# Graph attention, a spline layer and three graph-convolution layers over 1250 nodes

A Trainium2 kernel in raw Bass, and a series of changes to it. Each change is traced through the code, then its result is given.

DVE builds one-hot tiles from the edge indices for the edge counts in C16, ten rows of 128 nodes. For each of ten steps DVE masks C16, forms a biased score row in a three-slot ring EX, ACT takes the exponential, and both engines split the normalised weights into fp16 high and low halves in HL, which SP transposes into AT by DMA. PE multiplies the transposed weights with the feature halves hH and hL in five groups of two tiles (attend), and ACT copies the sums out of PSUM into AGG. A spline stage of 24 turns then runs between ACT, DVE and PE through a ring BHL, followed by normalisation and three convolution layers that reuse C16. Engines are ordered only by explicit semaphores, and many buffers share bytes of the zones Z1 to Z5 with buffers of earlier stages.

## The inputs

The reference program's inputs, by name, type and shape:

~~~text
x: float32 [1250, 512]
src: int32 [20000]
dst: int32 [20000]
L0_gnn_W: float32 [512, 512]
L0_gnn_a: float32 [1024, 1]
L0_gnn_base_w: float32 [512, 512]
L0_gnn_spline_w: float32 [512, 512, 8]
L1_gnn_W: float32 [3, 512, 512]
L1_gnn_b: float32 [3, 512]
L1_gnn_gamma: float32 [3, 512]
L1_gnn_beta: float32 [3, 512]
~~~

## The kernel

This version passes the check below. Parts that the changes do not touch are left out, as marked.

~~~python
from contextlib import ExitStack
import concourse.bass as bass
from concourse import mybir
F32 = mybir.dt.float32
F32R = mybir.dt.float32r
F16 = mybir.dt.float16
BF16 = mybir.dt.bfloat16
I32 = mybir.dt.int32
ALU = mybir.AluOpType
ACT = mybir.ActivationFunctionType
AX = mybir.AxisListType.X
P = 128
N = 1250
D = 512
E = 20000
LAYERS = 3
NT = -(-N // P)
NP = NT * P
DC = D // P
NG = 3
G = 418
NGP = NG * G
TAIL = N - (NT - 1) * P
LASTG = N - (NG - 1) * G
STRIP = 4
FINE = 32
KS = 5
WIN = P // FINE
STRIPS = NP // STRIP
THR = STRIPS + 2
VIS = 16
GROUPS = STRIPS // VIS
MOV = NT * STRIP
PER_BANK = VIS // 2
SLOT_SETS = ((0, 4 * VIS), (4 * VIS, STRIPS))
SUB = 16
STEPS = NP // SUB
WIDE = NT * SUB
CHUNKS = KS * P // WIN
EP = CHUNKS * P
NO_NODE = 4096
FAN = 4
BUFS = 3
LOTS = CHUNKS // VIS
SPL = 8
KB = SPL + 1
BLK = DC * D
INV_STEP = 2.5
LEAK = 0.2
BEND = 1 - LEAK
EPS = 1e-5
PAIR = 2
UNITS = KB * DC // PAIR
HALVES = DC // PAIR
TWINS = SPL // 2
TURNS = TWINS * HALVES
RING = 6
EARLY = 2
EXS = 4
YB = 4
SQUARE_BLOCKS = KB
FIRST_TILES = 5
V_STATS = {1: (0, 1), 2: (2,), 5: (5, 6), 6: (7, 8)}
V_DONE = {2: (0, 3), 7: (5, 9)}
S_STATS = {0: 4, 6: 9}
VECTORS_AT = {1: (0, 1), 2: (2, 3)}
VECTORS_OUT, BOUND_AT = 3, 4
BOUND = 1.02
ORDER, ORDER_SUM, ORDER_FLAG = 3, 5, 6
ROOTS_A, ROOTS_B = 2, 8
SCALES_A, SCALES_B = 4, 10
TURN_AT = (5, 6, 8, 9, 11, 12, 14, 15, 16, 17)
COLS = 4
ROW_AT, ST_AT, WA_AT, NORM_AT = 256, 384, 448, 460
ROUND_AT = 2
GROUP_TILES = ((0, 2), (2, 4), (4, 6), (6, 8), (8, 10))
OUT_AFTER = {3: 0, 5: 1, 7: 2}
ROWS_AT = (11, 17)
SCALE_STEP, SQUARES_STEP = 7, 4
AGG_NEEDED = (2, 4, 5)
DEG_AT = 256
SLOTS = 2
ERING = 3
HALF = 2 * P
WEIGHT_SCALE = 4096.0
LATE = 10
LATE_TURN = (1, 2, 2, 3, 3, 4, 5, 6)
XH_FREE = 9
XL_FREE = 14
LN_TILES = ((0, 6), (6, 10))
MEAN_BANKS = (4, 5, 0)
PIECES = [(c, 0, N) for c in range(DC - 1)] + [(DC - 1, g * G, min((g + 1) * G, N)) for g in range(NG)]
VAR_BANKS = (6, 1)
SUM_BANK = (7, 4, 4)
def build(nc, x, xT, src_flat, dst_flat, WT, a_c, wk, gwT, gvec, outT):
    c16_dram = nc.dram_tensor("c16_scratch", (P, NT, NP), F16, kind="Internal").ap()
    dv_dram = nc.dram_tensor("dv_scratch", (NP,), F32, kind="Internal").ap()
    with ExitStack() as ctx:
        def sem(name):
            return ctx.enter_context(nc.semaphore(name))
        base = 16512
        used = {}
        def at(name, col, shape, dt):
            size = 1
            for s in shape:
                size *= s
            size = size * (2 if dt in (F16, BF16) else 4)
            used[name] = (col, col + -(-size // 4))
            return nc.alloc_sbuf_tensor_at(name, [P, *shape], dt, offset=base + 4 * col)
        Z1, Z2, Z3, Z4, Z5 = 0, 12800, 31232, 36352, 50432
        AT = at("AT", Z1, [SLOTS, 2, NT, HALF], F16)
        SHIFTED = at("SHIFTED", Z1 + 5120, [NP], F32)
        OMW = at("OMW", Z1, [2, VIS, WIDE], F16)
# ... lines 114 to 123 left out
        JST = at("JST", Z1 + 4096, [2, D], F16)
        BF = at("BF", Z1 + 4608, [KS, THR], F16)
# ... lines 126 to 129 left out
        XT = at("XT", Z1, [DC, NGP], F32)
        LNS = at("LNS", Z1 + 5024, [NP], F32)
# ... lines 132 to 134 left out
        GWH = at("GWH", Z2, [DC, D], F32R)
        XH = at("XH", Z2 + 2048, [DC, NP], F32R)
        XL = at("XL", Z2 + 7168, [DC, NP], F32R)
        GSQ = at("GSQ", Z2 + 16384, [BLK], F16)
        GSQ1 = at("GSQ1", Z2 + 12288, [BLK], F16)
        GWf = at("GWf", Z4 + 11520, [DC, D], F32)
        GWL = at("GWL", Z2 + 16384, [DC, D], F32R)
        hx = at("hx", Z3, [NT, D], F32)
        EX = at("EX", Z4 + 2560, [ERING, NP], F32)
        MSK = at("MSK", Z4 + 2560, [ERING, 2 * NP], F16)
        HL = at("HL", Z4 + 6400, [2, 2, NP], F16)
        AGG = at("AGG", Z3, [DC, NGP], F32)
        Z = at("Z", Z3, [DC, NGP], F32)
        hH = at("hH", Z4, [NT, D], F16)
        hL = at("hL", Z4 + 11520, [NT, D], F16)
        OR = at("OR", Z4 + 5120, [BUFS, VIS, P], F16)
        OM = at("OM", Z4 + 8192, [BUFS, VIS, MOV], F16)
        jI = at("jI", Z4 + 9160, [STRIPS], I32)
        drise = at("drise", Z4 + 9480, [KS, FINE], F32)
        jrise = at("jrise", Z4 + 9640, [KS, FINE], F32)
        rises = at("rises", Z4 + 9800, [STRIPS], F32)
        rI = at("rI", Z4 + 10120, [STRIPS], I32)
        JSD = at("JSD", Z4 + 8960, [P], F32)
        UC = PAIR * G
        kx = at("kx", Z4, [7, UC], F32)
        kr, ka, kb = kx[:, 0:3, :], kx[:, 3:5, :], kx[:, 5:7, :]
        ks2 = [at("ks0", Z1 + 11424, [UC], F32), at("ks1", Z4 + 5856, [UC], F32)]
        kh2 = at("kh", Z4 + 6696, [2, 2, UC], F16)
        kh = [kh2[:, 0, :, :], kh2[:, 1, :, :]]
        km = at("km", Z4 + 8368, [UC], F16)
        BHL = at("BHL", Z1 + 6400, [RING, 2, PAIR, G], F16)
        sqs = [at("sq0", Z4, [DC, G], F32), at("sq1", Z4 + 1672, [DC, G], F32), at("sq2", Z4 + 5856, [DC, G], F32)]
        lnxs = [at("lnx0", Z4 + 3344, [G], F32), at("lnx1", Z4 + 3768, [G], F32), at("lnx2", Z4 + 7528, [G], F32)]
        lnps = [at("lnp0", Z4 + 4192, [G], F32), at("lnp1", Z4 + 4616, [G], F32), at("lnp2", Z4 + 7952, [G], F32)]
        YH = at("YH", Z4, [NT, D], F16)
        YL = at("YL", Z4 + 2560, [NT, D], F16)
        z5 = [Z5]
        def small(name, shape, dt=F32):
            h = at(name, z5[0], shape, dt)
            z5[0] = -(-used[name][1] // 8) * 8
            return h
        ident = small("ident", [P])
# ... lines 177 to 209 left out
        def later_small(name, shape, dt=F32):
            h = at(name, y5[0], shape, dt)
            y5[0] = -(-used[name][1] // 8) * 8
            return h
# ... lines 214 to 226 left out
        LOW = at("LOW", dvb_at, [NP], F32)
# ... lines 228 to 235 left out
        bank = ctx.enter_context(nc.psum_tensor("bank", [P, 8, 512], F32))
# ... lines 237 to 320 left out
        agg_out = sem("agg_out")
        xpad_set = sem("xpad_set")
        sumsq_set = sem("sumsq_set")
        sumsq_done = sem("sumsq_done")
        wscale_set = sem("wscale_set")
        wk_high = sem("wk_high")
        wk_low = sem("wk_low")
        c16_out = sem("c16_out")
        c16_in = sem("c16_in")
        k_far = sem("k_far")
        k_near = sem("k_near")
        k_clip = sem("k_clip")
        k_sq = sem("k_sq")
# ... lines 334 to 366 left out
        def wk_in(i):
            return wk_odd if i % 2 else wk_even
        def wk_count(i):
            return 16 * (i // 2 + 1)
        def each(ap, n):
            return bass.AP(ap.tensor, ap.offset, [ap.ap[0], [0, n], ap.ap[1]])
        def rows_of(row, n):
            return bass.AP(row.tensor, row.offset, [row.ap[0], [0, n], [FAN, row.ap[1][1] // FAN], [1, FAN]])
        def fanned(index, n):
            return bass.AP(index.tensor, index.offset, [index.ap[0], index.ap[1], [0, n // FAN], [1, FAN]])
        def down(col):
            return bass.AP(col.tensor, col.offset, [col.ap[0], [0, P]])
        def fours(onehot):
            return onehot.rearrange("p k (a b) -> p k a b", b=FAN)
        def ex(s):
            return EX[:, s % ERING, :]
        def mask_of(s):
            return MSK[:, s % ERING, 0:NP]
        def place(s):
            return s % (2 * SLOTS), 16 * (s // (2 * SLOTS) + 1)
        def turned(s, part):
            return AT[:, s // 2 % SLOTS, part, :, s % 2 * P:(s % 2 + 1) * P]
        def width_of(i):
            t0, t1 = GROUP_TILES[i]
            return min(t1 * P, NGP) - t0 * P
        def columns_of(i, part, j):
            t0 = GROUP_TILES[i][0]
            return AT[:, t0 // 2 % SLOTS, part, j, t0 % 2 * P:t0 % 2 * P + width_of(i)]
        def sums_of(i, k):
            return bank[:, 4 + k, 0:width_of(i)]
        def pair_done(p):
            return DC * (p + 1)
        flat_bank = bank[:, :, :].rearrange("p b c -> p (b c)")
        trow = flat_bank[:, 0:NP]
        def twin(n):
            return n // TURNS, TWINS - 1 - n % TURNS // HALVES, n % HALVES
        def weights(u):
            return WK0[:, u, :, :] if u < 2 else WKh[:, u - 2, :, :]
        def raw_weights(u):
            return WKf[:, u // 2, u % 2 * (BLK // 2):(u % 2 + 1) * (BLK // 2)]
        def ks(i):
            return ks2[i % 2]
        def silu_item(g, h):
            return g * HALVES + h + (2 * TURNS if g == NG - 1 else 0)
        def turn_item(n):
            return 2 * HALVES + n + (HALVES if n >= 2 * TURNS else 0)
        def silu_unit(g, h):
            return g * HALVES + h + (4 * TURNS if g == NG - 1 else 0)
        def turn_unit(n):
            return 2 * HALVES + 2 * n + (HALVES if n >= 2 * TURNS else 0)
        def wide(ap, m):
            return bass.AP(ap.tensor, ap.offset, [ap.ap[0], ap.ap[1], [0, m]])
        block = ctx.enter_context(nc.Block())
        @block.sync
        def _(sp):
# ... lines 422 to 430 left out
            sp.dma_start(hx[:, FIRST_TILES:NT - 1, :], x[FIRST_TILES * P:(NT - 1) * P, :].rearrange("(t p) d -> p t d", p=P)
                         ).then_inc(x_in, 16)
            sp.dma_start(hx[0:TAIL, NT - 1, :], x[(NT - 1) * P:N, :]).then_inc(x_in, 16)
            for i in range(KB):
                if i >= 2:
# ... lines 436 to 439 left out
            for s in range(NT):
                q, _ = place(s)
                if s // 2 >= SLOTS:
                    sp.wait_ge(agg_unit, pair_done(s // 2 - SLOTS))
                sp.wait_ge(att_high, s + 1)
                sp.dma_start(turned(s, 0), HL[:, s % 2, 0, :], transpose=True).then_inc(hi_in[q], 16)
                sp.wait_ge(att_low, s + 1)
                sp.dma_start(turned(s, 1), HL[:, s % 2, 1, :], transpose=True).then_inc(lo_in[q], 16)
                sp.dma_start(c16_dram[:, s, :], C16[:, s, :]).then_inc(c16_out, 16)
            sp.wait_ge(agg_unit, DC * len(GROUP_TILES))
            sp.dma_start(XT[:, :, 0:N], xT.rearrange("(c p) n -> p c n", p=P)).then_inc(xT_in, 16)
            for l in range(LAYERS):
                if l > 0:
                    sp.wait_ge(gw_low, l)
                    sp.wait_ge(gw_squares, l)
                sp.dma_start(GWf[:, :, :], gwT[l].rearrange("(c p) o -> p c o", p=P)).then_inc(gw_in, 16)
                if l == 0:
# ... lines 457 to 461 left out
                    sp.wait_ge(k_used, NG * UNITS + RING)
                    sp.wait_ge(c16_out, 16 * NT)
                    sp.dma_start(C16[:, :, :], c16_dram).then_inc(c16_in, 16)
            for i, (c, n0, n1) in enumerate(PIECES):
                sp.wait_ge(out_set, i + 1)
                sp.dma_start(outT[c * P:(c + 1) * P, n0:n1], Z[:, c, n0:n1]).then_inc(stored, 16)
            sp.wait_ge(stored, 16 * len(PIECES))
        @block.gpsimd
        def _(pool):
            nc.gpsimd.memset(hx[:, NT - 1, :], 0.0).then_inc(pads_set, 1)
            nc.gpsimd.iota(thr[:, :], pattern=[[STRIP, THR]], base=0, channel_multiplier=0,
                           allow_small_or_imprecise_dtypes=True)
# ... lines 474 to 484 left out
                                    pattern=[[-1, P]], channel_multiplier=1)
            pool.drain()
            nc.gpsimd.tensor_copy(ident16[:, :], ident[:, :]).then_inc(consts_set, 1)
            for t in range(NT):
                pool.wait_ge(h_high, t + 1)
                nc.gpsimd.tensor_tensor(hL[:, t, :], hx[:, t, :], hH[:, t, :], ALU.subtract).then_inc(h_low, 1)
            pool.wait_ge(agg_unit, DC * len(GROUP_TILES))
            nc.gpsimd.memset(XT[:, :, N:NGP], 0.0).then_inc(xpad_set, 1)
            nc.gpsimd.memset(LNS[:, NGP:NP], 0.0).then_inc(xpad_set, 1)
            def split_weights(l):
                pool.wait_ge(gw_high, l + 1)
                nc.gpsimd.tensor_tensor(GWL[:, :, :], GWf[:, :, :], GWH[:, :, :].bitcast(F32), ALU.subtract
                                        ).then_inc(gw_low, 1)
            pool.wait_ge(wk_low, 2 * KB)
            pool.wait_ge(gw_squares, 1)
            split_weights(0)
            pool.wait_ge(k_used, (NG - 1) * UNITS + RING + XH_FREE)
            nc.gpsimd.memset(XH[:, :, N:NP].bitcast(F32), 0.0).then_inc(xpads_zero, 1)
            pool.wait_ge(k_used, (NG - 1) * UNITS + RING + XL_FREE)
            nc.gpsimd.memset(XL[:, :, N:NP].bitcast(F32), 0.0).then_inc(xpads_zero, 1)
            pool.wait_ge(c16_in, 16)
            for t in range(NT):
                d = C16[:, t, t * P:(t + 1) * P]
                nc.gpsimd.tensor_tensor(d, d, ident16[:, :], ALU.add).then_inc(cf_set, 1)
            for l in range(1, LAYERS):
                pool.wait_ge(y_done, NT * l)
                split_weights(l)
        @block.scalar
        def _(act):
# ... lines 514 to 518 left out
            def rows_fanned(i):
                k0, k1 = SLOT_SETS[i]
                act.wait_ge(split_done, i + 1)
                nc.scalar.copy(rwin[:, k0:k1, :], wide(rI[:, k0:k1], FAN)).then_inc(rwin_set, 1)
# ... lines 523 to 546 left out
            def activations(t):
                act.wait_ge(ln_rows, 1 if t < FIRST_TILES else 2)
                nc.scalar.activation(hx[:, t, :], hx[:, t, :], ACT.Relu, bias=lnr[:, 1, t:t + 1],
                                     scale=lnr[:, 0, t:t + 1]).then_inc(h_rows, 1)
            def turned(t):
                act.wait_ge(h_turned, t + 1)
                if t >= 2:
                    act.wait_ge(strow_done, t - 1)
                nc.scalar.copy(hT[:, t % 2, :, :], bank[:, 3, :]).then_inc(h_cols, 1)
            def dots(t):
                act.wait_ge(strow_done, t + 1)
                if t >= 2:
                    act.wait_ge(st_done, t - 1)
                nc.scalar.copy(strow[0:COLS, t % 2, :], bank[0:COLS, 2, ROW_AT:ROW_AT + P]).then_inc(strow_set, 1)
            def columns_out():
                act.wait_ge(st_done, NT)
                nc.scalar.copy(st[:, :, :].rearrange("p t k -> p (t k)"), bank[:, 2, ST_AT:ST_AT + NT * COLS]
                               ).then_inc(st_set, 1)
# ... lines 565 to 573 left out
            def vector_bound():
                act.wait_ge(wa_norm, 1)
                nc.scalar.activation(bnd[:, 0:1], bank[:, 2, NORM_AT:NORM_AT + 1], ACT.Sqrt, bias=tiny[:, 0:1],
                                     scale=BOUND * D).then_inc(bound_in, 1)
# ... lines 578 to 613 left out
            rows_low(2)
            def exponential(s):
                act.wait_ge(bent, s + 1)
                act.wait_ge(exp_bias, s + 1)
                nc.scalar.activation(ex(s), ex(s), ACT.Exp, bias=bex[:, s:s + 1]).then_inc(exps, 1)
            def weight_high(s):
                act.wait_ge(inv_set, s + 1)
                if s >= 2:
                    q, full = place(s - 2)
                    act.wait_ge(hi_in[q], full)
                nc.scalar.mul(HL[:, s % 2, 0, :], ex(s), rden[:, s:s + 1]).then_inc(att_high, 1)
            def aggregated(i, k0, k1):
                t0 = GROUP_TILES[i][0] * P
                for k in range(k0, k1):
                    act.wait_ge(agg_unit, DC * i + k + 1)
                    nc.scalar.mul(AGG[:, k, t0:t0 + width_of(i)], sums_of(i, k), 1.0 / WEIGHT_SCALE).then_inc(agg_out, 1)
            def weights_high(u):
                act.wait_ge(wscale_set, 1)
                if u >= 2:
                    act.wait_ge(wk_low, u - 1)
                nc.scalar.mul(weights(u)[:, 0, :], raw_weights(u), wsc[:, 0:1]).then_inc(wk_high, 1)
            exponential(0)
            exponential(1)
            weight_high(0)
            for s in range(1, NT):
                weight_high(s)
                if s + 1 < NT:
                    exponential(s + 1)
                if s - 1 in OUT_AFTER:
                    aggregated(OUT_AFTER[s - 1], 2, DC)
                if s in OUT_AFTER:
                    aggregated(OUT_AFTER[s], 0, 2)
            aggregated(3, 0, DC)
            nc.scalar.activation(mv[:, 1, 0:1], tiny[:, 0:1], ACT.Silu)
            def agg_half(g, h):
                return AGG[:, PAIR * h:PAIR * h + PAIR, g * G:(g + 1) * G]
            def as_half(ap):
                return ap.rearrange("p (c n) -> p c n", c=PAIR)
            def middle(n):
                g, j, h = twin(n)
                if n >= 3:
                    act.wait_ge(k_cube, n - 2)
                nc.scalar.activation(as_half(kr[:, n % 3, :]), agg_half(g, h), ACT.Abs, bias=cen[:, j:j + 1],
                                     scale=INV_STEP).then_inc(k_far, 1)
            def nearest(n):
                act.wait_ge(k_far, n + 1)
                nc.scalar.activation(kr[:, n % 3, :], kr[:, n % 3, :], ACT.Abs, bias=cen[:, 4:5]).then_inc(k_near, 1)
            def clipped(n):
                act.wait_ge(k_near, n + 1)
                if n >= 2:
                    act.wait_ge(k_cube, n - 1)
                nc.scalar.activation(ka[:, n % 2, :], kr[:, n % 3, :], ACT.Relu, bias=cen[:, 5:6], scale=-1.0)
                nc.scalar.activation(kr[:, n % 3, :], kr[:, n % 3, :], ACT.Relu, bias=cen[:, 6:7], scale=-1.0
                                     ).then_inc(k_clip, 1)
            def scratch_free(i):
                if i >= 2:
                    act.wait_ge(k_low, i - 1)
            def squares_of(n, i):
                act.wait_ge(k_clip, n + 1)
                scratch_free(i)
                nc.scalar.activation(ks(i)[:, :], ka[:, n % 2, :], ACT.Square, scale=(1.0 / 6.0) ** 0.5)
                if n >= 2:
                    act.wait_ge(k_val, n - 1)
                nc.scalar.activation(kb[:, n % 2, :], kr[:, n % 3, :], ACT.Square, scale=(4.0 / 6.0) ** 0.5
                                     ).then_inc(k_sq, 1)
            def silu_of(g, h):
                act.wait_ge(agg_out, DC * AGG_NEEDED[g])
                scratch_free(silu_item(g, h))
                nc.scalar.activation(as_half(ks(silu_item(g, h))[:, :]), agg_half(g, h), ACT.Silu).then_inc(k_silu, 1)
            def silu_high(g, h):
                act.wait_ge(k_silu, g * HALVES + h + 1)
                act.wait_ge(k_used, silu_unit(g, h) + 1)
                nc.scalar.copy(BHL[:, silu_unit(g, h) % RING, 0, :, :], as_half(ks(silu_item(g, h))[:, :])
                               ).then_inc(k_high, 1)
            def turn_high(n):
                act.wait_ge(k_val, n + 1)
                if n >= 2:
                    act.wait_ge(k_lower, n - 1)
                nc.scalar.copy(kh[n % 2][:, 0, :], ks(turn_item(n))[:, :]).then_inc(k_high, 1)
            act.wait_ge(c16_out, 16 * NT)
            act.wait_ge(att_low, NT)
            q, full = place(NT - 1)
            act.wait_ge(lo_in[q], full)
            silu_of(0, 0)
            silu_of(0, 1)
            silu_high(0, 0)
            silu_high(0, 1)
            for u in range(4):
                weights_high(u)
            silu_of(1, 0)
            silu_of(1, 1)
            silu_high(1, 0)
            silu_high(1, 1)
            for u in range(4, LATE):
                weights_high(u)
            aggregated(4, 0, DC)
            middle(0)
            nearest(0)
            clipped(0)
            for n in range(NG * TURNS):
                i = turn_item(n)
                if n == 2 * TURNS:
                    silu_of(2, 0)
                    turn_high(n - 1)
                    silu_of(2, 1)
                    silu_high(2, 0)
                if n == 1:
                    turn_high(0)
                squares_of(n, i)
                if n == 0:
                    middle(1)
                    nearest(1)
                if n + 1 < NG * TURNS:
                    clipped(n + 1)
                if n + 2 < NG * TURNS:
                    middle(n + 2)
                if n == 2 * TURNS:
                    silu_high(2, 1)
# ... lines 732 to 739 left out
            def gw_squared(l, out):
                act.wait_ge(gw_in, 16 * (l + 1))
                nc.scalar.activation(out[:, :], GWf[:, :, :].rearrange("p c o -> p (c o)"), ACT.Square,
                                     accum_out=gsx[:, l, 0:1]).then_inc(gw_squares, 1)
            def width(g):
                return min((g + 1) * G, N) - g * G
            def high_part(g):
                act.wait_ge(ln_dev, g + 1)
                y = slice(g * G, g * G + width(g))
                nc.scalar.activation(XH[:, :, y], AGG[:, :, y], ACT.Relu).then_inc(x_high, 1)
            def squared(g):
                act.wait_ge(ln_dev, g + 1)
                nc.scalar.activation(sqs[g][:, :, :], AGG[:, :, g * G:(g + 1) * G], ACT.Square).then_inc(ln_sqr, 1)
            def deviations(i):
                t = slice(*LN_TILES[i])
                act.wait_ge(ln_var, i + 1)
                nc.scalar.activation(rsd[:, t], bank[:, VAR_BANKS[i], 0:t.stop - t.start], ACT.Sqrt, bias=tiny[:, 1:2],
                                     scale=1.0 / D).then_inc(ln_std, 1)
            def feature_high(l, t):
                act.wait_ge(y_done, l * NT + (t + 1))
                if l == 0:
                    act.wait_ge(ln_inv, 1 if t < LN_TILES[0][1] else 2)
                else:
                    act.wait_ge(gw_scale, l + 1)
                nc.scalar.mul(YH[:, t, :], bank[:, YB + t % YB, :], dvl[:, l, t:t + 1]).then_inc(y_high, 1)
            act.wait_ge(deg_read, 1)
            nc.scalar.activation(dvc[:, :], dvc[:, :], ACT.Sqrt, bias=1.0).then_inc(degs_out, 1)
            act.wait_ge(wk_low, 2 * KB)
            gw_squared(0, GSQ)
            act.wait_ge(k_used, (NG - 1) * UNITS + RING + 2 * HALVES)
# ... lines 770 to 807 left out
        def _(dve):
            V = nc.vector
# ... lines 810 to 824 left out
            def flat2(ap):
                return ap.rearrange("p a b -> p (a b)")
# ... lines 827 to 850 left out
            def stationary(buf, index):
                V.tensor_tensor(fours(OR[:, buf, :, :]), rows_of(iota[:, 0:P], VIS), fanned(index, P), ALU.is_equal)
            def moving(buf, index, ready):
                V.tensor_tensor(fours(OM[:, buf, :, :]), rows_of(iota[:, 0:MOV], VIS), fanned(index, MOV), ALU.is_equal
                                ).then_inc(ready, 1)
            def moving_wide(buf, index, ready):
                V.tensor_tensor(fours(OMW[:, buf, :, :]), rows_of(iota[:, :], VIS), fanned(index, WIDE), ALU.is_equal
                                ).then_inc(ready, 1)
            def row_sums(t):
# ... lines 860 to 863 left out
                V.bn_stats(bnx[:, t, :], hx[:, t, :])
            def row_moments(t0, t1):
                dve.drain()
                for t in range(t0, t1):
                    ins = V.bn_aggr(mvx[:, t, :], bnx[:, t, :])
                ins.then_inc(x_stats, 1)
            def row_scales(i, t0, t1, t2):
                dve.wait_ge(ln_rowstd, i + 1)
                V.reciprocal(lnr[:, 0, t0:t2], lnr[:, 0, t0:t2])
                dve.drain()
                V.scalar_tensor_tensor(lnr[:, 1, t0:t1], mvx[:, t0:t1, 0:1].rearrange("p t k -> p (t k)"), -1.0,
                                       lnr[:, 0, t0:t1], ALU.mult, ALU.mult)
                V.tensor_tensor(lnr[:, 1, t1:t2], mv[:, 1, t1:t2], lnr[:, 0, t1:t2], ALU.mult).then_inc(ln_rows, 1)
            def block_squares():
                dve.wait_ge(sq_done, 1)
                V.tensor_tensor_reduce(out=JSD[:, :], in0=ident[:, :], in1=bank[:, 3, 0:P], scale=1.0, scalar=0.0,
                                       op0=ALU.mult, op1=ALU.add, accum_out=wss[:, 0:1]).then_inc(sq_read, 1)
            def order_check():
                V.tensor_tensor(drise[:, :, :], dT[:, :, 1:FINE + 1], dT[:, :, 0:FINE], ALU.subtract)
# ... lines 883 to 888 left out
            def order_flag():
                dve.wait_ge(rises_done, 1)
                V.tensor_tensor(flag[0:1, 2:3], bank[0:1, 0, 0:1], flag[0:1, 1:2], ALU.add)
                dve.drain()
                V.tensor_copy(ctl[0:1, :], flag[0:1, 2:3]).then_inc(ctl_set, 1)
            def rounded(t):
                dve.wait_ge(h_rows, t + 1)
                V.tensor_copy(hH[:, t, :], hx[:, t, :]).then_inc(h_high, 1)
            def bounds():
                dve.wait_ge(bound_in, 1)
                V.tensor_scalar(bnd[:, 1:2], bnd[:, 0:1], LEAK, None, ALU.mult).then_inc(bound_set, 1)
            split(0)
            for n in range(GROUPS):
                if n >= BUFS:
                    dve.wait_ge(sub_counted, n - BUFS + 1)
                if n in (0, 4):
                    dve.wait_ge(rwin_set, 1 if n == 0 else 2)
                    dve.wait_ge(kwin_set, 1 if n == 0 else 2)
                stationary(n % BUFS, rwin[:, n * VIS:(n + 1) * VIS, :])
                moving(n % BUFS, kwin[:, n * VIS:(n + 1) * VIS, :], onehots)
# ... lines 909 to 954 left out
                                  ).then_inc(g_copied, 1)
                dve.wait_ge(g_copied, 1 + STEPS)
            V.memset(junk[:, 0:1], 0.0).then_inc(counts_final, 1)
            def largest(s):
                if s >= ERING:
                    dve.wait_ge(att_low, s - ERING + 1)
                V.tensor_scalar(mask_of(s), C16[:, s, :], 1.0, None, ALU.min).then_inc(mask_set, 1)
                dve.wait_ge(rows_copied, 3)
                dve.wait_ge(mask_set, s + 1)
                V.tensor_tensor_reduce(out=mask_of(s), in0=mask_of(s), in1=SHIFTED[:, :], scale=1.0, scalar=0.0,
                                       op0=ALU.mult, op1=ALU.max, accum_out=mx[:, 0, s:s + 1]).then_inc(masked, 1)
            def bias_column(s):
                t = slice(s, s + 1)
                dve.wait_ge(masked, s + 1)
                V.scalar_tensor_tensor(mx[:, 1, t], mx[:, 0, t], -1.0, near[:, t], ALU.mult, ALU.add)
                V.scalar_tensor_tensor(mx[:, 2, t], mx[:, 0, t], -LEAK, bnd[:, 1:2], ALU.mult, ALU.add)
                dve.drain()
                V.tensor_tensor(bex[:, t], mx[:, 1, t], mx[:, 2, t], ALU.min).then_inc(exp_bias, 1)
            def bent_row(s):
                dve.wait_ge(masked, s + 1)
                V.scalar_tensor_tensor(ex(s), trow, st[:, s, 2:3], LOW[:, :], ALU.add, ALU.max).then_inc(bent, 1)
            def attention(s):
                dve.wait_ge(exps, s + 1)
                V.scalar_tensor_tensor(ex(s), ex(s), 2.0, C16[:, s, :], ALU.min, ALU.mult, accum_out=den[:, s:s + 1]
                                       ).then_inc(att_set, 1)
                dve.wait_ge(att_set, s + 1)
                V.tensor_scalar(den[:, s:s + 1], den[:, s:s + 1], 1e-30, 1.0 / WEIGHT_SCALE, ALU.max, ALU.mult)
                dve.drain()
                V.reciprocal(rden[:, s:s + 1], den[:, s:s + 1]).then_inc(inv_set, 1)
            def attention_low(s):
                dve.wait_ge(att_high, s + 1)
                if s >= 2:
                    q, full = place(s - 2)
                    dve.wait_ge(lo_in[q], full)
                V.scalar_tensor_tensor(HL[:, s % 2, 1, :], ex(s), rden[:, s:s + 1], HL[:, s % 2, 0, :], ALU.mult, ALU.subtract
                                       ).then_inc(att_low, 1)
# ... lines 991 to 994 left out
            def weight_scale():
                dve.wait_ge(sumsq_done, 1)
                V.tensor_scalar(wsc[:, 1:2], bank[:, 3, 0:1], 1e-30, None, ALU.add)
                dve.drain()
                V.tensor_scalar(wsi[:, 0:1], wsc[:, 1:2].bitcast(I32), 23, None, ALU.arith_shift_right)
                dve.drain()
                V.tensor_scalar(wsi[:, 1:2], wsi[:, 0:1], 125, None, ALU.subtract)
                dve.drain()
                V.tensor_scalar(wsi[:, 0:1], wsi[:, 1:2], 1, None, ALU.arith_shift_right)
                dve.drain()
                V.tensor_scalar(wsi[:, 1:2], wsi[:, 0:1], -1, 141, ALU.mult, ALU.add)
                dve.drain()
                V.tensor_scalar(wsc[:, 0:1].bitcast(I32), wsi[:, 1:2], 23, None, ALU.arith_shift_left).then_inc(wscale_set, 1)
                dve.wait_ge(wscale_set, 1)
                V.reciprocal(wsc[:, 1:2], wsc[:, 0:1])
            def weights_low(m):
                dve.wait_ge(wk_high, m + 1)
                V.scalar_tensor_tensor(weights(m)[:, 1, :], raw_weights(m), wsc[:, 0:1], weights(m)[:, 0, :],
                                       ALU.mult, ALU.subtract).then_inc(wk_low, 1)
            def flat(ap):
                return ap.rearrange("p c n -> p (c n)")
            def cube_outer(n, i):
                dve.wait_ge(k_sq, n + 1)
                V.tensor_tensor(ks(i)[:, :], ka[:, n % 2, :], ks(i)[:, :], ALU.mult)
            def cube_inner(n):
                V.tensor_tensor(kb[:, n % 2, :], kr[:, n % 3, :], kb[:, n % 2, :], ALU.mult).then_inc(k_cube, 1)
            def spline(n, i):
                dve.wait_ge(k_cube, n + 1)
                V.tensor_tensor(ks(i)[:, :], ks(i)[:, :], kb[:, n % 2, :], ALU.subtract).then_inc(k_val, 1)
            def above(n):
                g, j, h = twin(n)
                dve.wait_ge(agg_out, DC * AGG_NEEDED[g])
                V.tensor_scalar(km[:, :].rearrange("p (c n) -> p c n", c=PAIR),
                                AGG[:, PAIR * h:PAIR * h + PAIR, g * G:(g + 1) * G], (j - 1.5) / INV_STEP, None,
                                ALU.is_ge).then_inc(k_mask, 1)
            def silu_low(g, h):
                i = silu_item(g, h)
                dve.wait_ge(k_high, i + 1)
                slot = BHL[:, silu_unit(g, h) % RING, :, :, :]
                V.tensor_tensor(flat(slot[:, 1, :, :]), ks(i)[:, :], flat(slot[:, 0, :, :]), ALU.subtract).then_inc(k_low, 1)
            def turn_low(n):
                i = turn_item(n)
                dve.wait_ge(k_high, i + 1)
                V.tensor_tensor(kh[n % 2][:, 1, :], ks(i)[:, :], kh[n % 2][:, 0, :], ALU.subtract).then_inc(k_low, 1)
            def both(u):
                return BHL[:, u % RING, :, :, :].rearrange("p i c n -> p i (c n)")
            def upper(n):
                u = turn_unit(n)
                dve.wait_ge(k_low, turn_item(n) + 1)
                dve.wait_ge(k_mask, n + 1)
                dve.wait_ge(k_used, u + 1)
                mask = bass.AP(km[:, :].tensor, km[:, :].offset, [km[:, :].ap[0], [0, 2], km[:, :].ap[1]])
                V.tensor_tensor(both(u), kh[n % 2], mask, ALU.mult).then_inc(k_upper, 1)
            def lower(n):
                u = turn_unit(n)
                dve.wait_ge(k_upper, n + 1)
                dve.wait_ge(k_used, u + 2)
                V.tensor_tensor(both(u + 1), kh[n % 2], both(u), ALU.subtract).then_inc(k_lower, 1)
            def copied(g):
                dve.wait_ge(k_used, g * UNITS + (UNITS + RING))
# ... lines 1055 to 1060 left out
            V.tensor_scalar(near[:, :], st[:, :, 3:4].rearrange("p t k -> p (t k)"), bnd[:, 0:1], None, ALU.add)
            for s in range(2):
                largest(s)
                bent_row(s)
                bias_column(s)
            attention(0)
            attention(1)
            attention_low(0)
            attention_low(1)
            largest(2)
            bent_row(2)
            bias_column(2)
            largest(3)
            for s in range(2, NT):
                attention(s)
                if s + 1 < NT:
                    if s > 2:
                        largest(s + 1)
                    bent_row(s + 1)
                    bias_column(s + 1)
                attention_low(s)
                if s == SQUARES_STEP:
                    block_squares()
                    dve.wait_ge(degs_done, 1)
                    V.tensor_copy(dvc[:, :], bank[:, 3, DEG_AT:DEG_AT + NT]).then_inc(deg_read, 1)
                    dve.wait_ge(sq_read, 1)
                    V.tensor_copy(wsc[:, 0:1], wss[:, 0:1]).then_inc(sumsq_set, 1)
                if s == SCALE_STEP:
                    weight_scale()
            silu_low(0, 0)
            silu_low(0, 1)
            for u in range(4):
                weights_low(u)
            silu_low(1, 0)
            silu_low(1, 1)
            for u in range(4, LATE):
                weights_low(u)
            def input_bounds():
                dve.wait_ge(gpar_in, 16)
                V.memset(gsx[:, 0, 1:2], 2.0)
                for l in range(1, LAYERS):
                    for k in range(2):
                        q = gpar[:, 1 + k, l, :]
                        V.tensor_tensor_reduce(out=gxj[:, l - 1, k, :], in0=q, in1=q, scale=1.0, scalar=0.0, op0=ALU.mult,
                                               op1=ALU.add, accum_out=gxw[:, l - 1, k:k + 1])
                dve.drain()
                for l in range(1, LAYERS):
                    ins = V.scalar_tensor_tensor(gsx[:, l, 1:2], gxw[:, l - 1, 0:1], float(NGP), gxw[:, l - 1, 1:2],
                                                 ALU.mult, ALU.add)
                ins.then_inc(gx_set, 1)
            for n in range(NG * TURNS):
                i = turn_item(n)
                fresh = n in (0, 2 * TURNS)
                if n == 2 * TURNS:
                    above(n - 1)
                    turn_low(n - 1)
                    upper(n - 1)
                    lower(n - 1)
                    silu_low(2, 0)
                if n >= TURNS and n % TURNS == TURNS // 2:
                    copied(n // TURNS - 1)
                if n == TURNS + 2:
                    input_bounds()
                cube_outer(n, i)
                if not fresh:
                    above(n - 1)
                    turn_low(n - 1)
                elif n:
                    silu_low(2, 1)
                cube_inner(n)
                if not fresh:
                    upper(n - 1)
                spline(n, i)
                if not fresh:
# ... lines 1135 to 1147 left out
            def added(g):
                chunk_sum(lnxs[g][:, :], XT[:, :, g * G:(g + 1) * G], lnps[g], ln_added)
# ... lines 1150 to 1155 left out
            def squares_added(g):
                dve.wait_ge(ln_sqr, g + 1)
                dve.drain()
                chunk_sum(LNS[:, g * G:(g + 1) * G], sqs[g], lnps[g], ln_sqadded)
# ... lines 1160 to 1164 left out
            def inverse(i):
# ... lines 1166 to 1168 left out
                dve.drain()
                V.tensor_tensor(dvl[:, 0, t], dvl[:, 0, t], rsd[:, t], ALU.mult).then_inc(ln_inv, 1)
            def feature_scale(l):
                dve.wait_ge(gw_sums, l + 1)
# ... lines 1173 to 1190 left out
            def feature_low(l, t):
                dve.wait_ge(y_high, l * NT + (t + 1))
                V.scalar_tensor_tensor(YL[:, t, :], bank[:, YB + t % YB, :], dvl[:, l, t:t + 1], YH[:, t, :],
                                       ALU.mult, ALU.subtract).then_inc(y_low, 1)
# ... lines 1195 to 1266 left out
        def _(pe):
# ... lines 1268 to 1302 left out
            def block_squares(i):
                pe.wait_ge(wk_in(i), wk_count(i))
                top = WKf[:, i, :].bitcast(BF16).rearrange("p (n k) -> p n k", k=2)[:, :, 1]
                for q in range(BLK // P):
                    part = top[:, q * P:(q + 1) * P]
                    ins = mm(bank[:, 3, 0:P], part, part, start=(i == 0 and q == 0),
                             stop=(i == SQUARE_BLOCKS - 1 and q == BLK // P - 1))
                if i == SQUARE_BLOCKS - 1:
                    ins.then_inc(sq_done, 1)
            def vector_norm():
                pe.wait_ge(wa_squared, 1)
                mm(bank[:, 2, NORM_AT:NORM_AT + 1], ones[:, :], wsum[:, 0:1], start=True, stop=True).then_inc(wa_norm, 1)
# ... lines 1315 to 1393 left out
            def attend(i, k):
                out = sums_of(i, k)
                t0, t1 = GROUP_TILES[i]
                for s in range(t0, t1):
                    q, full = place(s)
                    pe.wait_ge(hi_in[q], full)
                for j in range(NT):
                    for lhs in (hH, hL):
                        mm(out, lhs[:, j, k * P:(k + 1) * P], columns_of(i, 0, j), start=(j == 0 and lhs is hH), stop=False)
                for s in range(t0, t1):
                    q, full = place(s)
                    pe.wait_ge(lo_in[q], full)
                for j in range(NT):
                    ins = mm(out, hH[:, j, k * P:(k + 1) * P], columns_of(i, 1, j), start=False, stop=(j == NT - 1))
                ins.then_inc(agg_unit, 1)
            pe.wait_ge(h_low, NT)
            for i, (t0, t1) in enumerate(GROUP_TILES):
                for k in range(DC):
                    if i >= 1:
                        pe.wait_ge(agg_out, DC * (i - 1) + k + 1)
                    attend(i, k)
                if i == 2:
                    pe.wait_ge(sumsq_set, 1)
                    mm(bank[:, 3, 0:1], ones[:, :], wsc[:, 0:1], start=True, stop=True).then_inc(sumsq_done, 1)
            def means(g):
                pe.wait_ge(ln_added, g + 1)
                mm(bank[:, MEAN_BANKS[g], 0:G], ones[:, :], lnxs[g][:, :], start=True, stop=True).then_inc(ln_sum, 1)
            def variances(i):
                pe.wait_ge(ln_sqadded, i + 2)
# ... lines 1423 to 1427 left out
            def weight_norm(l):
                pe.wait_ge(gw_squares, l + 1)
                pe.wait_ge(gx_set, 1)
                mm(bank[:, SUM_BANK[l], 0:2], ones[:, :], gsx[:, l, :], start=True, stop=True).then_inc(gw_sums, 1)
# ... lines 1432 to 1441 left out
            def silu_units(g):
                for h in range(HALVES):
                    pe.wait_ge(k_low, silu_item(g, h) + 1)
                    unit(g, h, silu_unit(g, h))
            pe.wait_ge(masked, NT)
            pe.wait_ge(bent, NT)
            pe.wait_ge(wscale_set, 1)
            pe.wait_ge(wk_low, HALVES)
            silu_units(0)
            pe.wait_ge(agg_out, DC * len(GROUP_TILES))
            silu_units(1)
            for g in range(NG):
# ... lines 1454 to 1456 left out
                for t in range(TURNS):
                    n, u = g * TURNS + t, HALVES + 2 * t
                    pe.wait_ge(k_upper, n + 1)
                    if g == 0:
                        pe.wait_ge(wk_low, u + 1)
                    unit(g, u, turn_unit(n))
                    if g == 2 and t == TURNS - 3:
# ... lines 1464 to 1525 left out
_ORDER = ["x", "xT", "src_flat", "dst_flat", "WT", "a_c", "wk", "gwT", "gvec"]
def kernel(**inputs):
# ... lines 1528 to 1552 left out
    aps = [nc.dram_tensor(f"in_{k}", arrays[k].shape, mybir.dt.from_np(arrays[k].dtype), kind="ExternalInput").ap()
           for k in _ORDER]
    out = nc.dram_tensor("outT", (D, N), F32, kind="ExternalOutput").ap()
# ... lines 1556 to 1559 left out
~~~

## The check

Each version is built for the chip and then run in the instruction-level simulator with its race detector on. The run must end, and the outputs must be finite and agree with the reference within bounds. A version can fail by a data race (a PSUM bank conflict among them), a semaphore race, a deadlock, NaN or inf, wrong values, a read of memory that it has not written, or a refusal by the build. The simulator fills memory that was never written with NaN and refuses most reads of bytes that still belong to an earlier tile.

## Change 1, to the kernel above

~~~diff
--- before.py
+++ after.py
@@ -388,7 +388,7 @@
             return AT[:, s // 2 % SLOTS, part, :, s % 2 * P:(s % 2 + 1) * P]
         def width_of(i):
             t0, t1 = GROUP_TILES[i]
-            return min(t1 * P, NGP) - t0 * P
+            return min(t1 * P, N) - t0 * P
         def columns_of(i, part, j):
             t0 = GROUP_TILES[i][0]
             return AT[:, t0 // 2 % SLOTS, part, j, t0 % 2 * P:t0 % 2 * P + width_of(i)]
@@ -633,16 +633,18 @@
                     act.wait_ge(wk_low, u - 1)
                 nc.scalar.mul(weights(u)[:, 0, :], raw_weights(u), wsc[:, 0:1]).then_inc(wk_high, 1)
             exponential(0)
-            exponential(1)
-            weight_high(0)
-            for s in range(1, NT):
-                weight_high(s)
-                if s + 1 < NT:
-                    exponential(s + 1)
+            for s in range(NT):
+                if s == 0:
+                    weight_high(0)
+                    exponential(1)
+                else:
+                    if s + 1 < NT:
+                        exponential(s + 1)
+                    weight_high(s)
+                if s in OUT_AFTER:
+                    aggregated(OUT_AFTER[s], 0, 2)
                 if s - 1 in OUT_AFTER:
                     aggregated(OUT_AFTER[s - 1], 2, DC)
-                if s in OUT_AFTER:
-                    aggregated(OUT_AFTER[s], 0, 2)
             aggregated(3, 0, DC)
             nc.scalar.activation(mv[:, 1, 0:1], tiny[:, 0:1], ACT.Silu)
             def agg_half(g, h):
@@ -1064,21 +1066,18 @@
                 bent_row(s)
                 bias_column(s)
             attention(0)
-            attention(1)
+            largest(2)
             attention_low(0)
-            attention_low(1)
-            largest(2)
             bent_row(2)
             bias_column(2)
-            largest(3)
-            for s in range(2, NT):
+            for s in range(1, NT):
                 attention(s)
-                if s + 1 < NT:
-                    if s > 2:
-                        largest(s + 1)
-                    bent_row(s + 1)
-                    bias_column(s + 1)
+                if s + 2 < NT:
+                    largest(s + 2)
                 attention_low(s)
+                if s + 2 < NT:
+                    bent_row(s + 2)
+                    bias_column(s + 2)
                 if s == SQUARES_STEP:
                     block_squares()
                     dve.wait_ge(degs_done, 1)
~~~

The change stops width_of at N instead of NGP, and reorders the exponential, weight_high and aggregated calls on ACT and the largest, bent_row and bias_column calls on DVE. Two things are to be checked: whether every AGG column up to NGP that silu_of and middle read holds a value written for it, and whether the EX and MSK ring slots are reused only after their last readers.

GROUP_TILES ends with (8, 10), so width_of(4) is now min(1280, 1250) - 1024 = 226, and `nc.scalar.mul(AGG[:, k, t0:t0 + width_of(i)], ...)` stops at column 1249. AGG rows are NGP = 1254 wide, and agg_half(2, h) spans columns 836 to 1253. AGG and hx both start at Z3, 4 * 1254 = 5016 words against 10 * 512 = 5120. Columns 1250 to 1253 of each chunk therefore still hold hx bytes when they are read. The agg_out count does not depend on the width, so no wait notices.

For the ring, largest(s) with s >= 3 waits for att_low >= s - 2, which is attention_low(s - 3). That call waited for att_high, so weight_high(s - 3) has read the row too. Slots are reused only after their last readers.

The ring holds, and the break is in AGG. At n = 14 the turn loop issues middle(16), where twin(16) gives g = 2; its Abs reads `agg_half(g, h)` up to column 1253, and those bytes belong to the earlier tensor hx.

Verdict: it reads memory that it has not written, or goes out of bounds.

Result: the version read memory that it had not written, or went out of bounds.

~~~text
RuntimeError: Attempt to read data for sbuf tensor AGG_84 (id: 41) accessed memory that's potentially conflicting with
  - hx_80 (line 109, 
~~~

## Change 2, to the kernel above

~~~diff
--- before.py
+++ after.py
@@ -76,15 +76,17 @@
 GROUP_TILES = ((0, 2), (2, 4), (4, 6), (6, 8), (8, 10))
 OUT_AFTER = {3: 0, 5: 1, 7: 2}
 ROWS_AT = (11, 17)
-SCALE_STEP, SQUARES_STEP = 7, 4
+OWN_MASKS = 2
+SCALE_STEP, SQUARES_STEP = 6, 4
+WEIGHTS_AT = {7: 0, 8: 1}
 AGG_NEEDED = (2, 4, 5)
 DEG_AT = 256
 SLOTS = 2
 ERING = 3
 HALF = 2 * P
 WEIGHT_SCALE = 4096.0
-LATE = 10
-LATE_TURN = (1, 2, 2, 3, 3, 4, 5, 6)
+LATE = 8
+LATE_TURN = (0, 1, 1, 2, 2, 3, 3, 4, 5, 6)
 XH_FREE = 9
 XL_FREE = 14
 LN_TILES = ((0, 6), (6, 10))
@@ -691,15 +693,14 @@
                     act.wait_ge(k_lower, n - 1)
                 nc.scalar.copy(kh[n % 2][:, 0, :], ks(turn_item(n))[:, :]).then_inc(k_high, 1)
             act.wait_ge(c16_out, 16 * NT)
+            silu_of(0, 0)
             act.wait_ge(att_low, NT)
-            q, full = place(NT - 1)
-            act.wait_ge(lo_in[q], full)
-            silu_of(0, 0)
             silu_of(0, 1)
             silu_high(0, 0)
             silu_high(0, 1)
-            for u in range(4):
-                weights_high(u)
+            aggregated(3, 0, DC)
+            weights_high(2)
+            weights_high(3)
             silu_of(1, 0)
             silu_of(1, 1)
             silu_high(1, 0)
@@ -717,12 +718,7 @@
                     turn_high(n - 1)
                     silu_of(2, 1)
                     silu_high(2, 0)
-                if n == 1:
-                    turn_high(0)
                 squares_of(n, i)
-                if n == 0:
-                    middle(1)
-                    nearest(1)
                 if n + 1 < NG * TURNS:
                     clipped(n + 1)
                 if n + 2 < NG * TURNS:
@@ -894,6 +890,8 @@
             def rounded(t):
                 dve.wait_ge(h_rows, t + 1)
                 V.tensor_copy(hH[:, t, :], hx[:, t, :]).then_inc(h_high, 1)
+                dve.wait_ge(h_high, t + 1)
+                V.tensor_tensor(hL[:, t, :], hx[:, t, :], hH[:, t, :], ALU.subtract).then_inc(h_low, 1)
             def bounds():
                 dve.wait_ge(bound_in, 1)
                 V.tensor_scalar(bnd[:, 1:2], bnd[:, 0:1], LEAK, None, ALU.mult).then_inc(bound_set, 1)
@@ -958,7 +956,8 @@
             def largest(s):
                 if s >= ERING:
                     dve.wait_ge(att_low, s - ERING + 1)
-                V.tensor_scalar(mask_of(s), C16[:, s, :], 1.0, None, ALU.min).then_inc(mask_set, 1)
+                if s < OWN_MASKS:
+                    V.tensor_scalar(mask_of(s), C16[:, s, :], 1.0, None, ALU.min).then_inc(mask_set, 1)
                 dve.wait_ge(rows_copied, 3)
                 dve.wait_ge(mask_set, s + 1)
                 V.tensor_tensor_reduce(out=mask_of(s), in0=mask_of(s), in1=SHIFTED[:, :], scale=1.0, scalar=0.0,
@@ -1087,14 +1086,29 @@
                     V.tensor_copy(wsc[:, 0:1], wss[:, 0:1]).then_inc(sumsq_set, 1)
                 if s == SCALE_STEP:
                     weight_scale()
+            weights_low(0)
+            weights_low(1)
             silu_low(0, 0)
             silu_low(0, 1)
-            for u in range(4):
-                weights_low(u)
+            weights_low(2)
+            weights_low(3)
             silu_low(1, 0)
             silu_low(1, 1)
-            for u in range(4, LATE):
-                weights_low(u)
+            weights_low(4)
+            weights_low(5)
+            cube_outer(0, turn_item(0))
+            cube_inner(0)
+            spline(0, turn_item(0))
+            dve.wait_ge(agg_unit, DC * len(GROUP_TILES))
+            weights_low(6)
+            weights_low(7)
+            above(0)
+            turn_low(0)
+            upper(0)
+            lower(0)
+            for u in range(LATE, 2 * KB):
+                if LATE_TURN[u - LATE] == 0:
+                    weights_low(u)
             def input_bounds():
                 dve.wait_ge(gpar_in, 16)
                 V.memset(gsx[:, 0, 1:2], 2.0)
~~~

The change limits DVE's own mask writes to s < OWN_MASKS, adds the hL subtraction to rounded, and rearranges weight, aggregation and turn 0 calls on ACT and DVE. Two things are to be checked: whether each hL tile has one ordered writer and h_low counts completed tiles, and whether mask_set reaches s + 1 with the mask written for every s in largest.

rounded(t) on DVE writes hH[:, t, :], waits for h_high >= t + 1, then writes hL[:, t, :] with `.then_inc(h_low, 1)`. Pool's loop is untouched: `pool.wait_ge(h_high, t + 1)`, then a subtraction into the same hL[:, t, :], also raising h_low. Both writes start from the same h_high count, and neither engine waits for the other's h_low. Every tile has two unordered writers. h_low also rises by two per tile, so `pe.wait_ge(h_low, NT)`, meant for ten tiles, can pass after five.

OWN_MASKS is 2, so largest(0) and largest(1) write their masks and bring mask_set to 2. For s >= 2 the diff removes both the mask write and the increment and adds neither elsewhere. largest(2) would stop at `dve.wait_ge(mask_set, s + 1)`, wanting 3.

That stop is met second. The DVE queue from largest(0) to the turns holds no rounded call, so rounding stands ahead of it, and the two writes to hL have already collided.

Verdict: it fails with a data race.

Result: the version failed with a data race.

~~~text
RaceCondition: Single-core race (core 0)
WRITE(hL_87) without proper synchronization with prior op WRITE(hL_87) which is DVE instruction #84, but this WRITE is only synchronized with DVE instructions through #83.
Prior Instruction I-1398 : DVE TensorTensor wait:S[h_high]>=1 out=[dt.float16@hL_87_set:[[5120, 128], [1, 512]]] in=[dt.float32@hx_80_set:[[5120, 128], [1, 512]], dt.float16@hH_86_set:[[5120, 128], [1, 512]]] op=AluOpType.subtract  update:S[h_low]++1
Current Instruction I-294 :  PL TensorTensor wait:S[h_high]>=1 out=[dt.float16@hL_87_set:[[5120, 128], [1, 512]]] in=[dt.float32@hx_80_set:[[5120, 128], [1, 512]], dt.float16@hH_86_set:[[5120, 128], [1, 512]]] op=AluOpType.subtract  update:S[h_low]++1
~~~

## Change 3, to the kernel above

~~~diff
--- before.py
+++ after.py
@@ -156,18 +156,18 @@
         rI = at("rI", Z4 + 10120, [STRIPS], I32)
         JSD = at("JSD", Z4 + 8960, [P], F32)
         UC = PAIR * G
-        kx = at("kx", Z4, [7, UC], F32)
+        kx = at("kx", Z4 + 3400, [7, UC], F32)
         kr, ka, kb = kx[:, 0:3, :], kx[:, 3:5, :], kx[:, 5:7, :]
-        ks2 = [at("ks0", Z1 + 11424, [UC], F32), at("ks1", Z4 + 5856, [UC], F32)]
-        kh2 = at("kh", Z4 + 6696, [2, 2, UC], F16)
+        ks2 = [at("ks0", Z1 + 11424, [UC], F32), at("ks1", Z4 + 2560, [UC], F32)]
+        kh2 = at("kh", Z4, [2, 2, UC], F16)
         kh = [kh2[:, 0, :, :], kh2[:, 1, :, :]]
-        km = at("km", Z4 + 8368, [UC], F16)
+        km = at("km", Z4 + 1672, [UC], F16)
         BHL = at("BHL", Z1 + 6400, [RING, 2, PAIR, G], F16)
-        sqs = [at("sq0", Z4, [DC, G], F32), at("sq1", Z4 + 1672, [DC, G], F32), at("sq2", Z4 + 5856, [DC, G], F32)]
-        lnxs = [at("lnx0", Z4 + 3344, [G], F32), at("lnx1", Z4 + 3768, [G], F32), at("lnx2", Z4 + 7528, [G], F32)]
-        lnps = [at("lnp0", Z4 + 4192, [G], F32), at("lnp1", Z4 + 4616, [G], F32), at("lnp2", Z4 + 7952, [G], F32)]
-        YH = at("YH", Z4, [NT, D], F16)
-        YL = at("YL", Z4 + 2560, [NT, D], F16)
+        sqs = [at("sq0", Z4 + 3400, [DC, G], F32), at("sq1", Z4 + 5072, [DC, G], F32), at("sq2", Z4, [DC, G], F32)]
+        lnxs = [at("lnx0", Z4 + 6744, [G], F32), at("lnx1", Z4 + 7168, [G], F32), at("lnx2", Z4 + 1672, [G], F32)]
+        lnps = [at("lnp0", Z4 + 7592, [G], F32), at("lnp1", Z4 + 8016, [G], F32), at("lnp2", Z4 + 2096, [G], F32)]
+        YH = at("YH", Z4 + 3400, [NT, D], F16)
+        YL = at("YL", Z4 + 5960, [NT, D], F16)
         z5 = [Z5]
         def small(name, shape, dt=F32):
             h = at(name, z5[0], shape, dt)
@@ -445,7 +445,8 @@
                 sp.dma_start(turned(s, 0), HL[:, s % 2, 0, :], transpose=True).then_inc(hi_in[q], 16)
                 sp.wait_ge(att_low, s + 1)
                 sp.dma_start(turned(s, 1), HL[:, s % 2, 1, :], transpose=True).then_inc(lo_in[q], 16)
-                sp.dma_start(c16_dram[:, s, :], C16[:, s, :]).then_inc(c16_out, 16)
+                for t in range(2 * s - 2, 2 * s) if 1 <= s <= NT // 2 else ():
+                    sp.dma_start(c16_dram[:, t, :], C16[:, t, :]).then_inc(c16_out, 16)
             sp.wait_ge(agg_unit, DC * len(GROUP_TILES))
             sp.dma_start(XT[:, :, 0:N], xT.rearrange("(c p) n -> p c n", p=P)).then_inc(xT_in, 16)
             for l in range(LAYERS):
~~~

The change moves the spline, normalisation, YH and YL buffers to other columns of Z4, and issues the C16 stores two per step from step 1 to step NT // 2. Two things are to be checked: whether kh, km and kx are written only after the last reads of hH, EX and HL beneath them, and whether each C16 row is final when stored and counted once in c16_out.

kh takes Z4 to Z4 + 1672 and km the next 418 words, inside hH's 2560. ks1 and kx (Z4 + 3400 to Z4 + 9252) lie over EX, 2560 to 6400, and HL, 6400 to 8960. ACT passes `act.wait_ge(att_low, NT)` before any silu_of: attention_low(9) reads EX last and waited for weight_high(9). aggregated(4, 0, DC) then waits for agg_unit up to 20 ahead of middle(0) and turn_high(0). Count 20 ends all reads of hH, and attend(4, k) waited for hi_in and lo_in of steps 8 and 9, the last transposes of both HL slots. DVE writes km in above(0), after cube_outer waited for k_sq, which ACT raises behind aggregated(4, 0, DC).

Steps s = 1 to 5 store rows 2s - 2 and 2s - 1: rows 0 to 9 once, 10 * 16 = 160. Each store follows att_low >= s + 1, and DVE waits for sub_copied to reach GROUPS ahead of every largest, so the rows are final. ACT waits for 160 before silu_of, and SP before reloading C16.

Verdict: it passes the check.

Result: the version passed the check.

## Change 4, on top of change 3

~~~diff
--- before.py
+++ after.py
@@ -76,15 +76,15 @@
 GROUP_TILES = ((0, 2), (2, 4), (4, 6), (6, 8), (8, 10))
 OUT_AFTER = {3: 0, 5: 1, 7: 2}
 ROWS_AT = (11, 17)
-SCALE_STEP, SQUARES_STEP = 7, 4
+SCALE_STEP, SQUARES_STEP = 6, 4
 AGG_NEEDED = (2, 4, 5)
 DEG_AT = 256
 SLOTS = 2
 ERING = 3
 HALF = 2 * P
 WEIGHT_SCALE = 4096.0
-LATE = 10
-LATE_TURN = (1, 2, 2, 3, 3, 4, 5, 6)
+LATE = 8
+LATE_TURN = (0, 1, 1, 2, 2, 3, 3, 4, 5, 6)
 XH_FREE = 9
 XL_FREE = 14
 LN_TILES = ((0, 6), (6, 10))
@@ -445,7 +445,7 @@
                 sp.dma_start(turned(s, 0), HL[:, s % 2, 0, :], transpose=True).then_inc(hi_in[q], 16)
                 sp.wait_ge(att_low, s + 1)
                 sp.dma_start(turned(s, 1), HL[:, s % 2, 1, :], transpose=True).then_inc(lo_in[q], 16)
-                for t in range(2 * s - 2, 2 * s) if 1 <= s <= NT // 2 else ():
+                for t in range(2 * s, min(2 * s + 2, NT)):
                     sp.dma_start(c16_dram[:, t, :], C16[:, t, :]).then_inc(c16_out, 16)
             sp.wait_ge(agg_unit, DC * len(GROUP_TILES))
             sp.dma_start(XT[:, :, 0:N], xT.rearrange("(c p) n -> p c n", p=P)).then_inc(xT_in, 16)
@@ -489,6 +489,11 @@
             for t in range(NT):
                 pool.wait_ge(h_high, t + 1)
                 nc.gpsimd.tensor_tensor(hL[:, t, :], hx[:, t, :], hH[:, t, :], ALU.subtract).then_inc(h_low, 1)
+            pool.wait_ge(wscale_set, 1)
+            for u in range(LATE):
+                if u >= 2:
+                    pool.wait_ge(wk_low, u - 1)
+                nc.gpsimd.tensor_scalar(weights(u)[:, 0, :], raw_weights(u), wsc[:, 0:1], None, ALU.mult).then_inc(wk_high, 1)
             pool.wait_ge(agg_unit, DC * len(GROUP_TILES))
             nc.gpsimd.memset(XT[:, :, N:NGP], 0.0).then_inc(xpad_set, 1)
             nc.gpsimd.memset(LNS[:, NGP:NP], 0.0).then_inc(xpad_set, 1)
@@ -644,7 +649,6 @@
                     aggregated(OUT_AFTER[s - 1], 2, DC)
                 if s in OUT_AFTER:
                     aggregated(OUT_AFTER[s], 0, 2)
-            aggregated(3, 0, DC)
             nc.scalar.activation(mv[:, 1, 0:1], tiny[:, 0:1], ACT.Silu)
             def agg_half(g, h):
                 return AGG[:, PAIR * h:PAIR * h + PAIR, g * G:(g + 1) * G]
@@ -692,38 +696,42 @@
                     act.wait_ge(k_lower, n - 1)
                 nc.scalar.copy(kh[n % 2][:, 0, :], ks(turn_item(n))[:, :]).then_inc(k_high, 1)
             act.wait_ge(c16_out, 16 * NT)
+            silu_of(0, 0)
             act.wait_ge(att_low, NT)
-            q, full = place(NT - 1)
-            act.wait_ge(lo_in[q], full)
-            silu_of(0, 0)
             silu_of(0, 1)
             silu_high(0, 0)
             silu_high(0, 1)
-            for u in range(4):
-                weights_high(u)
+            aggregated(3, 0, DC)
             silu_of(1, 0)
             silu_of(1, 1)
             silu_high(1, 0)
             silu_high(1, 1)
-            for u in range(4, LATE):
-                weights_high(u)
-            aggregated(4, 0, DC)
+            for s in (NT - 2, NT - 1):
+                q, full = place(s)
+                act.wait_ge(hi_in[q], full)
+                act.wait_ge(lo_in[q], full)
             middle(0)
             nearest(0)
             clipped(0)
-            for n in range(NG * TURNS):
+            squares_of(0, turn_item(0))
+            aggregated(4, 0, DC)
+            turn_high(0)
+            middle(1)
+            nearest(1)
+            clipped(1)
+            middle(2)
+            nearest(2)
+            for u in range(LATE, 2 * KB):
+                if LATE_TURN[u - LATE] == 0:
+                    weights_high(u)
+            for n in range(1, NG * TURNS):
                 i = turn_item(n)
                 if n == 2 * TURNS:
                     silu_of(2, 0)
                     turn_high(n - 1)
                     silu_of(2, 1)
                     silu_high(2, 0)
-                if n == 1:
-                    turn_high(0)
                 squares_of(n, i)
-                if n == 0:
-                    middle(1)
-                    nearest(1)
                 if n + 1 < NG * TURNS:
                     clipped(n + 1)
                 if n + 2 < NG * TURNS:
@@ -1088,14 +1096,29 @@
                     V.tensor_copy(wsc[:, 0:1], wss[:, 0:1]).then_inc(sumsq_set, 1)
                 if s == SCALE_STEP:
                     weight_scale()
+            weights_low(0)
+            weights_low(1)
             silu_low(0, 0)
             silu_low(0, 1)
-            for u in range(4):
-                weights_low(u)
+            weights_low(2)
+            weights_low(3)
             silu_low(1, 0)
             silu_low(1, 1)
-            for u in range(4, LATE):
-                weights_low(u)
+            weights_low(4)
+            weights_low(5)
+            cube_outer(0, turn_item(0))
+            cube_inner(0)
+            spline(0, turn_item(0))
+            dve.wait_ge(agg_unit, DC * len(GROUP_TILES))
+            weights_low(6)
+            weights_low(7)
+            above(0)
+            turn_low(0)
+            upper(0)
+            lower(0)
+            for u in range(LATE, 2 * KB):
+                if LATE_TURN[u - LATE] == 0:
+                    weights_low(u)
             def input_bounds():
                 dve.wait_ge(gpar_in, 16)
                 V.memset(gsx[:, 0, 1:2], 2.0)
@@ -1109,9 +1132,9 @@
                     ins = V.scalar_tensor_tensor(gsx[:, l, 1:2], gxw[:, l - 1, 0:1], float(NGP), gxw[:, l - 1, 1:2],
                                                  ALU.mult, ALU.add)
                 ins.then_inc(gx_set, 1)
-            for n in range(NG * TURNS):
+            for n in range(1, NG * TURNS):
                 i = turn_item(n)
-                fresh = n in (0, 2 * TURNS)
+                fresh = n in (1, 2 * TURNS)
                 if n == 2 * TURNS:
                     above(n - 1)
                     turn_low(n - 1)
@@ -1126,7 +1149,7 @@
                 if not fresh:
                     above(n - 1)
                     turn_low(n - 1)
-                elif n:
+                elif n > 1:
                     silu_low(2, 1)
                 cube_inner(n)
                 if not fresh:
@@ -1413,7 +1436,7 @@
                     if i >= 1:
                         pe.wait_ge(agg_out, DC * (i - 1) + k + 1)
                     attend(i, k)
-                if i == 2:
+                if i == 1:
                     pe.wait_ge(sumsq_set, 1)
                     mm(bank[:, 3, 0:1], ones[:, :], wsc[:, 0:1], start=True, stop=True).then_inc(sumsq_done, 1)
             def means(g):
~~~

The change gives Pool the high halves of the first LATE weight units, leaves ACT the later ones, and moves turn 0, scale and C16 store steps earlier and the last aggregation calls later. Two things are to be checked: whether kx, kh and km are written only after the last reads of the hH, EX and HL bytes they overlay, and whether each wk_high count seen by weights_low implies that its own unit is written.

kx spans Z4 + 3400 to Z4 + 9252, over EX and HL but clear of hH, which ends at Z4 + 2560. Before middle(0), ACT has waited for att_low >= 10 and for hi_in and lo_in of steps 8 and 9, the last users of the two HL slots. kh and km do lie over hH: turn_high(0) follows aggregated(4, 0, DC) with agg_unit 20, and above(0) follows DVE's own wait for 20. The overlays hold.

Pool raises wk_high for units 0 to 7, and its unit 7 waits for wk_low >= 6. LATE_TURN[0] is 0, so ACT calls weights_high(8), which waits for wk_low >= 7. That count is weights_low(6), whose wk_high wait needed only Pool's units 0 to 6.

From there Pool's unit 7 and ACT's unit 8 are unordered; ACT's earlier wait for k_val rests on spline(0), before weights_low(6). weights_low(7) waits for wk_high >= 8, which seven counts plus either unit satisfy. If ACT's comes first, DVE reads weights(7)[:, 0, :] before Pool has written it.

Verdict: it fails with a semaphore race.

Result: the version failed with a semaphore race.

~~~text
SemaphoreRace: Activation (I-686) increments semaphore 194:wk_high from 8 to 9 and is not ordered after DVE (I-1810)'s wait for it >= 8, which can be met by Pool (I-327) (incremented it to 8) and also by this update: on hardware the wait may pass after either.
~~~

## Change 5, to the kernel above

~~~diff
--- before.py
+++ after.py
@@ -324,6 +324,7 @@
         sumsq_done = sem("sumsq_done")
         wscale_set = sem("wscale_set")
         wk_high = sem("wk_high")
+        wk_early = sem("wk_early")
         wk_low = sem("wk_low")
         c16_out = sem("c16_out")
         c16_in = sem("c16_in")
@@ -445,7 +446,8 @@
                 sp.dma_start(turned(s, 0), HL[:, s % 2, 0, :], transpose=True).then_inc(hi_in[q], 16)
                 sp.wait_ge(att_low, s + 1)
                 sp.dma_start(turned(s, 1), HL[:, s % 2, 1, :], transpose=True).then_inc(lo_in[q], 16)
-                sp.dma_start(c16_dram[:, s, :], C16[:, s, :]).then_inc(c16_out, 16)
+                for t in range(2 * s, min(2 * s + 2, NT)):
+                    sp.dma_start(c16_dram[:, t, :], C16[:, t, :]).then_inc(c16_out, 16)
             sp.wait_ge(agg_unit, DC * len(GROUP_TILES))
             sp.dma_start(XT[:, :, 0:N], xT.rearrange("(c p) n -> p c n", p=P)).then_inc(xT_in, 16)
             for l in range(LAYERS):
~~~

The change declares a semaphore wk_early and issues the C16 stores to c16_dram two rows per step, over the first NT // 2 steps of the transpose loop. Two things are to be checked: whether every C16 row holds its final counts when its store is issued, and whether each row is stored exactly once so that c16_out reaches 16 * NT before C16's bytes are rewritten.

Each store stands behind `sp.wait_ge(att_low, s + 1)`. att_low 1 comes from attention_low(0), which DVE issues after `dve.wait_ge(sub_copied, GROUPS)`, so counting is over before the first store. From there largest(s) and attention(s) take C16[:, s, :] only as an input. Storing rows 8 and 9 at step 4 therefore reads the values they would have at steps 8 and 9.

`range(2 * s, min(2 * s + 2, NT))` gives 0 and 1 at s = 0, 2 and 3 at s = 1, up to 8 and 9 at s = 4, and is empty from s = 5, where it starts at 10. Ten stores of 16 make 160 = 16 * NT. The Trainium skill's page on DMA bandwidth and descriptors says only the full count shows that all data has landed, and both waits ask for it: ACT before silu_of(0, 0), and SP before `sp.dma_start(C16[:, :, :], c16_dram)`. Pool's addition into C16 waits for c16_in from that reload. wk_early is merely declared.

Verdict: it passes the check.

Result: the version passed the check.

## Change 6, to the kernel above

~~~diff
--- before.py
+++ after.py
@@ -633,12 +633,14 @@
                     act.wait_ge(wk_low, u - 1)
                 nc.scalar.mul(weights(u)[:, 0, :], raw_weights(u), wsc[:, 0:1]).then_inc(wk_high, 1)
             exponential(0)
-            exponential(1)
-            weight_high(0)
-            for s in range(1, NT):
-                weight_high(s)
-                if s + 1 < NT:
-                    exponential(s + 1)
+            for s in range(NT):
+                if s == 0:
+                    weight_high(0)
+                    exponential(1)
+                else:
+                    if s + 1 < NT:
+                        exponential(s + 1)
+                    weight_high(s)
                 if s - 1 in OUT_AFTER:
                     aggregated(OUT_AFTER[s - 1], 2, DC)
                 if s in OUT_AFTER:
@@ -1064,21 +1066,18 @@
                 bent_row(s)
                 bias_column(s)
             attention(0)
-            attention(1)
+            largest(2)
             attention_low(0)
-            attention_low(1)
-            largest(2)
             bent_row(2)
             bias_column(2)
-            largest(3)
-            for s in range(2, NT):
+            for s in range(1, NT):
                 attention(s)
-                if s + 1 < NT:
-                    if s > 2:
-                        largest(s + 1)
-                    bent_row(s + 1)
-                    bias_column(s + 1)
+                if s + 2 < NT:
+                    largest(s + 2)
                 attention_low(s)
+                if s + 2 < NT:
+                    bent_row(s + 2)
+                    bias_column(s + 2)
                 if s == SQUARES_STEP:
                     block_squares()
                     dve.wait_ge(degs_done, 1)
~~~

The change issues exponential(s + 1) before weight_high(s) on ACT from s = 1, and on DVE runs largest, bent_row and bias_column two steps ahead of attention. Two things are to be checked: whether largest(s + 2) writes its MSK slot only after all readers of the EX row in those bytes have finished, and whether the waits on bent, exp_bias, exps, inv_set and att_high form no cycle between ACT and DVE.

EX and MSK share three slots of 1280 words, and largest(s + 2) writes slot (s + 2) % 3 = (s - 1) % 3. For s >= 1 it waits for att_low >= s, the increment of attention_low(s - 1). After bent_row, the users of ex(s - 1) are exponential, attention, weight_high and attention_low. attention(s - 1) waited for exps >= s, and attention_low(s - 1) for att_high >= s, which weight_high(s - 1) raises. One count covers all four. largest(2) is the first use of slot 2.

ACT's order from s = 2 is exponential(s), weight_high(s - 1), exponential(s + 1), weight_high(s); for s = 1 the first two are swapped. DVE's is attention(s - 1), largest(s + 1), attention_low(s - 1), bent_row(s + 1), bias_column(s + 1), attention(s). exponential(s + 1) needs bent and exp_bias at s + 2, behind attention_low(s - 1), which needs weight_high(s - 1), issued earlier on ACT. weight_high(s) needs inv_set from attention(s), which needs exponential(s), also earlier. Each of these waits points back to a call already issued in the other queue, so no circle closes.

Verdict: it passes the check.

Result: the version passed the check.
